# A change to a kernel

A Trainium2 kernel in raw Bass. Each change is traced through the code before it is run; then its result is given, and at the end why.

## The inputs

The reference program's inputs, by name, type and shape:

~~~text
x: float32 [12500, 256]
src: int32 [200000]
dst: int32 [200000]
edge_weight: float32 [200000]
L0_gnn_W: float32 [2, 4, 256, 32]
L0_gnn_b: float32 [2, 4, 32]
L0_gnn_att: float32 [1, 4, 64]
L0_gnn_scale: float32 [2, 4, 32]
L0_gnn_offset: float32 [2, 4, 32]
L1_gnn_W_msg: float32 [512, 256]
L1_gnn_b_msg: float32 [256]
L1_gnn_W_upd: float32 [512, 256]
L1_gnn_b_upd: float32 [256]
L1_gnn_gamma: float32 [256]
L1_gnn_beta: float32 [256]
~~~

## The kernel

This version passes the check below. Parts that the changes do not touch are left out, as marked.

~~~python
import concourse.bass as bass
from concourse import mybir
from contextlib import ExitStack
f32 = mybir.dt.float32
i32 = mybir.dt.int32
bf16 = mybir.dt.bfloat16
f16 = mybir.dt.float16
ALU = mybir.AluOpType
ACT = mybir.ActivationFunctionType
AX = mybir.AxisListType
N = 12500
E = 200000
NT = 98
NP = 49
LASTR = N - 97 * 128
NROW = NT * 128
# ... lines 17 to 20 left out
PERT = 17
LASTC = 12
NCH = 97 * PERT + LASTC
NG = -(-NCH // 4)
NC = 13
NH = 7
BL = 3
NB = 108
# ... lines 29 to 36 left out
PIECE = 5
NQ = 4
# ... lines 39 to 49 left out
C_ID, C_IO, C_LT, C_PID, C_TIL, C_DUMP, C_LIM = 0, 128, 256, 384, 385, 398, 400
# ... lines 51 to 71 left out
U_EDGE = {"u0": 13, "u1": 12}
U_ROOT = 2 + 16
U_NORM = 7 + U_ROOT
U_X1 = 11 + U_ROOT + U_NORM
U_MID = U_X1 + 2
U_FIN = 5 + 2 * U_NORM
TABS = [(kind, c0, min(c0 + 4, NC)) for kind in range(2) for c0 in range(0, NC, 4)]
# ... lines 79 to 87 stand in the diff
SHARED.update({"g_" + n: ("b_" + m, 2 * NP) for n, m in (("n1", "nm"), ("b1", "bn"), ("a1", "ag"))})
SHARED.update({f"f_g{g + 4}": (f"e_g{g}", 16 * ((NGA - g + 3) // 4)) for g in range(4)})
SHARED.update({"e_" + n: ("s_" + m, NB) for n, m in (("d", "val"), ("u", "u"), ("oh", "q"), ("it", "c"), ("mk", "oc"), ("ix", "od"), ("ti", "df"))})
# ... lines 91 to 97 stand in the diff
            e.wait_ge(sem, v)
    else:
        e.wait_ge(sem, v)
def drive(e, total, u, body, head=1, tail=0):
# ... lines 102 to 112 left out
            yield j, g - 8 * j
def tile_of(n):
    return min(n // PERT, NT - 1)
LAST_ROW = [min(2 * PERT * (p + 1), NCH) - 1 for p in range(NP)]
# ... lines 117 to 124 stand in the diff
    for p in range(NP):
        start, per = hurry.get(p, (steps, 1))
        for o in range(steps):
            g = first[p] + (o if o < start else start + (o - start) // per)
            at.setdefault(g, []).append((p, o))
# ... lines 130 to 136 stand in the diff
    return max(0, tile_of(min(4 * j + 3, NCH - 1)) // 2 + 1 - QL)
def dense(g, at):
    return at.get(g, ())
def sorting(body):
# ... lines 141 to 146 left out
def halves(g):
    return min(2 * g, -(-NCH // 2))
def gate(e, s):
    e.sem_inc(s, 1)
def known(j, *conditions):
    return isinstance(j, int) and any(f(j) for f in conditions)
def gnn(nc, x, xT, src, dst, ew, srcB, dstB, ewB, dst0, W0, b0, att, scale, offset, Wm, bm, Wu, bu, gam, bet, cst, out):
    ctx = ExitStack()
    with ctx:
# ... lines 156 to 158 left out
        def S(name):
            name = SHARED[name][0] if name in SHARED else name
            if name not in sems:
                sems[name] = ctx.enter_context(nc.semaphore("q_" + name))
            return sems[name]
        def base(name):
            return SHARED[name][1] if name in SHARED else 0
        def waitn(e, name, v):
            if not isinstance(v, int) or v > 0:
                e.wait_ge(S(name), v + base(name))
# ... lines 169 to 183 left out
        d_p = dram("d_p", (NROW, 256))
# ... lines 185 to 188 left out
        big = sb("big", [128, NT + 1, 256])
# ... lines 190 to 195 left out
        ident = c[:, C_ID:C_ID + 128]
# ... lines 197 to 207 left out
        wm = sb("wm", [128, 2, 512])
        wut = sb("wut", [128, 2, 256])
        bbt = sb("bbt", [128, 256])
        def carve(buf, start=0):
            at = [start]
            def take(*shape):
                n = 1
                for s in shape:
                    n *= s
                v = buf[:, at[0]:at[0] + n]
                at[0] += n
                assert at[0] <= buf.shape[1], at[0]
                if len(shape) == 1:
                    return v
                names = "abcd"[:len(shape)]
                return v.rearrange(f"p ({' '.join(names)}) -> p {' '.join(names)}",
                                   **{k: s for k, s in zip(names, shape)})
            return take
        PS = [ctx.enter_context(nc.psum_tensor(f"ps{i}", [128, 512], f32)) for i in range(8)]
# ... lines 227 to 232 left out
        def q4(ap):
            return ap.rearrange("p (a b) -> p a b", a=4)
        def q2(ap):
            return ap.rearrange("p (a b) -> p a b", a=2)
# ... lines 237 to 244 left out
        take = carve(scr[:, :])
# ... lines 246 to 248 left out
        flat = big[:, :, :].rearrange("p a b -> p (a b)")
        take = carve(flat)
# ... lines 251 to 270 left out
        take = carve(flat, 9856)
# ... lines 272 to 276 left out
        take = carve(flat)
# ... lines 278 to 281 left out
        take = carve(flat, 256)
# ... lines 283 to 286 left out
        take = carve(tabs[:, :])
# ... lines 288 to 290 left out
        take = carve(scr[:, :])
# ... lines 292 to 304 left out
        take = carve(A)
        padi = take(128).bitcast(i32)
        before = take(100)
        diag = take(100)
        thr, first, rows, part, lower, flag, wide, wlr = (take(1) for _ in range(8))
# ... lines 310 to 330 left out
        take = carve(A)
# ... lines 332 to 343 left out
        def FS(j):
            return q2(PS[1 + j % 2][:, 0:256])
        def SD(j):
            return PS[1 + j % 2][:, 256:264]
# ... lines 348 to 358 stand in the diff
        take = carve(scr[:, 0:4096])
        SW.append(take(PIECE, 256))
        OHW = [take(PIECE, 128) for _ in range(3)]
        IT = [take(128) for _ in range(3)]
        TI = take(NT, NQ).bitcast(i32)
        XR = scr[:, 4096:4608].rearrange("p (a b) -> p a b", a=2)
        XTQ = q4(w0[:, :, :].rearrange("p a b -> p (a b)"))
        def turn(H, ring):
# ... lines 367 to 372 stand in the diff
        GM, BB = attb[:, :], scb[:, :]
        take = carve(big[:, :, :].rearrange("p a b -> p (a b)"))
        uS = take(1600).bitcast(i32)
        uD = take(1600).bitcast(i32)
# ... lines 377 to 388 left out
        def sm(g, a, n):
            return small[:, g % 4, a:a + n]
# ... lines 391 to 399 left out
        def done(j, last, lag=0):
            return isinstance(j, int) and not 0 <= j - lag < last
        def AC(p):
            return q2(PS[4 + p % 2][:, :])
# ... lines 404 to 427 left out
        def _(e):
# ... lines 429 to 471 left out
            e.dma_start(wm[:, :, 0:256], Wm[0:256, :].rearrange("(k p) n -> p k n", p=128)).then_inc(s_w, 16)
            e.dma_start(wm[:, :, 256:512], Wm[256:512, :].rearrange("(k p) n -> p k n", p=128)).then_inc(s_w, 16)
# ... lines 474 to 514 left out
            for g in range(E_END):
# ... lines 516 to 528 left out
                for p, o in dense(g, AT_B):
# ... lines 530 to 536 left out
                    if o == 17:
                        waitn(e, "b_pq", pq(p, 0) + 1)
                        e.dma_start(pair(d_p, p), PB).then_inc(S("b_s3"), 16)
# ... lines 540 to 549 left out
            def spread(n):
                waitn(e, "f_ot", BL * (n - 1))
                r0, r1 = 4 * BL * n, min(4 * BL * (n + 1), NS)
                e.dma_start(LBC[n % 2][:, 0:(r1 - r0) * 128], d_loc[r0:r1, :].rearrange("(o a) b -> o (a b)", o=1).to_broadcast([128, (r1 - r0) * 128]))\
                 .then_inc(S(f"f_l{n % 2}"), 16)
            spread(0)
            for g in range(F_END):
                if g % BL == 0 and BL * (g // BL + 1) < NG:
# ... lines 558 to 572 stand in the diff
                        else:
                            e.dma_start(out[p * 256:p * 256 + 128, :], UH[p % 3][:, 0, :]).then_inc(S(f"g_st{p % 3}"), 16)
                            e.dma_start(out[p * 256 + 128:N, :], UH[p % 3][0:LASTR, 1, :]).then_inc(S(f"g_st{p % 3}"), 16)
            finished(e)
        @block.gpsimd
        def _(e):
# ... lines 579 to 587 left out
            e.indirect_dma_start(out=row_i[0:NT + 1, :], out_offset=None, in_=dst.rearrange("(p c) -> p c", p=125),
# ... lines 589 to 592 left out
            def sort(j):
                q = j - 8
                if 0 <= q < NB:
# ... lines 596 to 598 left out
                    e.indirect_dma_start(out=FWN[q % 2], out_offset=None, in_=d_ts[0:256 * (k + 1), :],
# ... lines 600 to 612 left out
                if 0 <= q < NB:
# ... lines 614 to 622 left out
                    e.tensor_scalar(EQ[q % 2][L], EQ[q % 2][L], 0.0, None, ALU.is_equal).then_inc(S("s_eq"), 1)
# ... lines 624 to 626 left out
                if 0 <= j - 7 < 2 * NC:
                    k, cc = (j - 7) // NC, (j - 7) % NC
                    t, d = ((dstF, gD.bitcast(i32)), (srcF, gS.bitcast(i32)))[k]
                    e.indirect_dma_start(out=d[:, cc, :], out_offset=None, in_=t,
# ... lines 631 to 634 left out
            def gath0(g):
# ... lines 636 to 638 left out
                e.indirect_dma_start(out=GB[g % 4].rearrange("p a b -> p (a b)"), out_offset=None, in_=runs_m,
# ... lines 640 to 642 left out
            stored_own(e)
            stored_p(e)
            waitn(e, "e_d", NGA)
# ... lines 646 to 654 stand in the diff
                finished(e)
                for u, v in ((uS, src), (uD, dst), (uW, ew)):
                    e.dma_start(u[0:LS, :], v.rearrange("(p c) -> p c", p=LS)).then_inc(S("u_l"), 16)
                e.dma_start(wm[:, :, 0:256], Wm[0:256, :].rearrange("(k p) n -> p k n", p=128)).then_inc(S("u_l"), 16)
                e.dma_start(wm[:, :, 256:512], Wm[256:512, :].rearrange("(k p) n -> p k n", p=128)).then_inc(S("u_l"), 16)
# ... lines 660 to 665 left out
                def edges(name, tables, acc):
                    def one(j, g, i):
                        waitn(e, name + "v", j * U_EDGE[name] + U_KEYS[name])
                        go(e)
                        for t, k, o in tables:
                            e.indirect_dma_start(out=o[0:LS, :], out_offset=None, in_=t,
# ... lines 672 to 674 left out
                        e.indirect_dma_start(out=acc, out_offset=bass.IndirectOffsetOnAxis(ap=uix[0:LS, :], axis=0),
# ... lines 676 to 679 left out
                def middle(j, g, i):
# ... lines 681 to 690 left out
                    e.dma_start(d_p[bass.ds(j * 128, 128), :], vPQ[:, 0:256]).then_inc(S("u_s"), 16)
# ... lines 692 to 694 left out
                edges("u1", ((d_p, uk2, uG), (d_q, uki, uQ)), acc1)
# ... lines 696 to 713 left out
        def _(e):
# ... lines 715 to 718 left out
            e.activation(tfp[L], doubled(tileA[L]), ACT.Copy).then_inc(S("s_pc"), 1)
            e.wait_ge(S("s_inw"), 32)
            e.activation(payp[L, :, 3], doubled(wB[L]), ACT.Copy).then_inc(S("s_pc"), 1)
            e.activation(payp[L, :, 1], doubled(tileA[L]), ACT.Copy, scale=128.0).then_inc(S("s_pc"), 1)
            def parts(j):
                if j == 1:
                    e.wait_ge(S("s_wr"), 1)
                    e.activation(payp[L, :, 4], doubled(wB[L]), ACT.Copy).then_inc(S("s_pc"), 1)
                if j == 2:
                    e.wait_ge(S("s_prep"), P_NODE)
                    e.activation(payp[L, :, 2], doubled(srB[L]), ACT.Relu, bias=1.0).then_inc(S("s_pc"), 1)
                if j == 3:
                    e.wait_ge(S("s_prep"), P_DST)
                    e.activation(payp[L, :, 0], doubled(dsB[L].bitcast(f32)), ACT.Copy).then_inc(S("s_pc"), 1)
                    e.wait_ge(S("s_wr"), 2)
                    e.activation(payp[L, :, 5], doubled(wB[L]), ACT.Copy).then_inc(S("s_pc"), 1)
                if j in (38, 42):
# ... lines 736 to 739 left out
                    e.activation(grid(locT[:, 0:n * 128], 128), gD[:, h * NH:h * NH + n, :], ACT.Copy).then_inc(S("lt"), 1)
            def block(n):
# ... lines 742 to 744 left out
                if kind == 0:
                    e.activation(tabN[:, c0 * 32:c1 * 32, :], v, ACT.Copy, scale=-1.0).then_inc(s_At, 1)
                else:
                    e.activation(tabS[:, c0 * 32:c1 * 32, :], v, ACT.Copy).then_inc(s_At, 1)
            def evict(q, k):
# ... lines 750 to 752 left out
                e.activation(MSG[q % 2][:, c0:c1, 0:FW], grid(PS[6 + (NE * q + k) % 2][:, 0:(c1 - c0) * FW], FW), ACT.Copy).then_inc(S("s_ev"), 1)
            def upright(q, k):
                waitn(e, "s_tr", 4 * q + k + 1)
                waitn(e, "s_ex", NE * (q - 1))
                n = min(4, PC - 4 * k)
                e.activation(SELT[q % 2][:, 4 * k:4 * k + n, :], q4(PS[4 + k % 2][:, :])[:, 0:n, :], ACT.Copy).then_inc(S("s_sel"), 1)
            def sort(j):
                x, r, l, b = j - 9, j - 8, j - 1, j - 2
                q = j - 3 - LAG
                if 0 <= q < NP:
                    waitn(e, "a_gm", q + 1)
                    waitn(e, f"a_sp{q % 3}", 16 * (q // 3))
                    e.activation(SPL[q % 3][:, :, 0:FW], TS[q % 4], ACT.Copy).then_inc(S("a_hi"), 1)
                q = j - 4 - LAG
                if 0 <= q < NP:
                    waitn(e, "a_r", q + 1)
                    e.activation(SPL[q % 3][:, :, FW:2 * FW], RS, ACT.Copy).then_inc(S("a_m"), 1)
# ... lines 770 to 773 left out
                if 0 <= b < NB:
# ... lines 775 to 777 left out
                    e.activation(TOTS[b % 2][0:NT, :], PS[b % 2][0:NT, 128:256], ACT.Copy).then_inc(S("s_ts"), 1)
# ... lines 779 to 782 left out
                if 0 <= l < NB:
                    waitn(e, "s_L", l + 1)
                    waitn(e, "s_L2", l - 1)
                    e.activation(LB[l % 2], PS[l % 2][:, 0:NT], ACT.Copy).then_inc(S("s_lb"), 1)
                if 0 <= x < NB:
                    evict(x, 2)
                if 0 <= b < NB:
                    waitn(e, "s_L2", b + 1)
                    waitn(e, "s_pr", b - 1)
                    e.activation(LB2[b % 2][L], PS[b % 2][L, 256:256 + NT], ACT.Copy).then_inc(S("s_l2"), 1)
# ... lines 793 to 795 left out
                if 0 <= k < NP:
# ... lines 797 to 799 left out
                    e.activation(TS[k % 4][:, :, 0:128], q2(PS[3][:, 256:512]), ACT.Relu).then_inc(S("a_re"), 1)
# ... lines 801 to 807 left out
                if 0 <= q < NB:
# ... lines 809 to 811 left out
                    e.activation(DD[q % 2], v[:, 0, :].unsqueeze(2).to_broadcast([128, COLS, 2]), ACT.Copy).then_inc(S("s_pt"), 1)
                    waitn(e, "s_id", 3 * (q - 3))
                    e.activation(PT[q % 4], v[:, 1:NPART, :], ACT.Copy).then_inc(S("s_pt"), 1)
# ... lines 815 to 822 left out
            def weigh(g):
                waitn(e, f"e_g{g % 4}", 16 * (g // 4 + 1))
                waitn(e, "e_d", g - 2)
                for s in range(PIECE):
                    v = GB[g % 4][:, s, :]
                    a = e.activation(SW[g % 3][:, s, 0:128], v[:, 0:128], ACT.Copy, scale=v[:, FW + 1:FW + 2])
# ... lines 829 to 838 left out
            def own(j, o):
                if o == 1:
                    waitn(e, "d_mm", j + 1)
                    e.activation(FS(j), FS(j), ACT.Relu).then_inc(S("d_re"), 1)
# ... lines 843 to 846 left out
                if o == 7:
                    waitn(e, "d_var", j + 1)
                    e.activation(SD(j), sm(j % 2, 56, 8), ACT.Sqrt).then_inc(S("d_sq"), 1)
            def node(p, o):
# ... lines 851 to 867 left out
                if o == 14:
# ... lines 869 to 871 left out
                    e.activation(XT1, q4(PS[3][:, :]), ACT.Copy).then_inc(S("b_xt"), 1)
                if o == 16:
                    waitn(e, "b_s3", 16 * p)
                    waitn(e, "b_mm", pq(p, 0) + 1)
# ... lines 876 to 882 stand in the diff
                for j, o in owned(g):
                    own(j, o)
                for p, o in dense(g, AT_B):
                    node(p, o)
# ... lines 887 to 941 stand in the diff
        def _(e):
            e.wait_ge(s_pad, 4)
            e.wait_ge(s_A, A_M)
# ... lines 945 to 949 left out
            def block(n):
# ... lines 951 to 953 left out
                for cc in range(c0, c1):
                    v = (gD, gS)[kind][:, cc, :]
                    m = e.transpose(PS[7][:, (cc - c0) * 128:(cc - c0 + 1) * 128], v, ident)
# ... lines 957 to 965 left out
            def expand(q, k):
                c0, c1 = EVS[k]
                waitn(e, "s_ev", NE * q + k - 1)
                for cc in range(c0, c1):
                    for i in range(3):
                        m = e.matmul(PS[6 + (NE * q + k) % 2][:, (cc - c0) * FW:(cc - c0 + 1) * FW], SELT[q % 2][:, cc, :],
                                     FWN[q % 2][:, i * FW:(i + 1) * FW], start=(i == 0), stop=(i == 2))
                m.then_inc(S("s_ex"), 1)
            def turned(q, k):
                waitn(e, "s_sel", 4 * q + k - 1)
                for cc in range(min(4, PC - 4 * k)):
                    m = e.matmul(PS[4 + k % 2][:, cc * 128:(cc + 1) * 128], OHD[q % 2][:, 4 * k + cc, :], idb, start=True, stop=True)
                m.then_inc(S("s_tr"), 1)
            def sort(j):
                x, r, l, b, f, q = j - 9, j - 8, j - 1, j - 2, j - 4, j - 6
                if 0 <= x < NB:
                    waitn(e, f"s_fw{x % 2}", 16 * (x // 2 + 1))
                    waitn(e, "s_sel", 4 * (x + 1))
                    expand(x, 0)
# ... lines 985 to 991 left out
                if 0 <= x < NB:
                    expand(x, 1)
# ... lines 994 to 1001 left out
                if 0 <= x < NB:
                    expand(x, 2)
# ... lines 1004 to 1021 left out
                if 0 <= x < NB:
                    expand(x, 3)
# ... lines 1024 to 1052 left out
            e.matmul(PS[0][0:NB, 128:128 + NT], NPC[0:NT, :], ident[0:NT, 0:NT], start=True, stop=True).then_inc(S("ip"), 1)
# ... lines 1054 to 1082 left out
            def node(p, o):
                if o == 13:
                    waitn(e, "b_pq", pq(p, 0))
                    waitn(e, "b_xt", p)
                    waitn(e, "b_nm", 2 * (p + 1))
                    for b in range(2):
                        for k in range(2):
                            m = e.transpose(PS[3][:, (2 * b + k) * 128:(2 * b + k + 1) * 128], XN[:, b, k * 128:(k + 1) * 128], ident)
                    m.then_inc(S("b_tr"), 1)
                if o == 15 or (o == 17 and p < QL):
                    n = (o - 15) // 2
                    waitn(e, "b_xt", p + 1)
                    waitn(e, "b_pq", pq(p, n))
                    for b in range(2):
                        v = PS[3][:, b * 256:b * 256 + 256]
                        for k in range(2):
                            m = e.matmul(v, XT1[:, 2 * b + k, :], wm[:, k, n * 256:n * 256 + 256], start=(k == 0), stop=(n == k == 1))
# ... lines 1100 to 1102 left out
            def edge0(g):
# ... lines 1104 to 1113 left out
                for s in range(PIECE):
                    first, end = (i == s == 0), (i == NQ - 1 and s == PIECE - 1)
                    m = e.matmul(AC(p)[:, h, :], OHW[g % 3][:, s, :], SW[g % 3][:, s, :], start=first, stop=end)
                m.then_inc(S("e_d"), 1)
            for g in range(E_END):
                if g < NGA:
                    edge0(g)
                for j, o in owned(g):
                    own(j, o)
                for p, o in dense(g, AT_B):
# ... lines 1124 to 1187 stand in the diff
                        waitn(e, name + "v", j * U_EDGE[name] + 1)
                        e.transpose(PS[0][0:LS, 0:LS], ukf[0:LS, :].to_broadcast([LS, LS]), ident[0:LS, 0:LS])\
                         .then_inc(S(name + "p"), 1)
                        waitn(e, name + "v", j * U_EDGE[name] + U_EDGE[name] - 1)
# ... lines 1192 to 1196 left out
                def middle(j, g, i):
                    waitn(e, "umv", j * U_MID + U_X1)
                    for k in range(2):
                        m = e.transpose(PS[2][:, k * 128:(k + 1) * 128], vN[:, k * 128:(k + 1) * 128], ident)
                    m.then_inc(S("ump"), 1)
                    waitn(e, "umv", j * U_MID + U_MID - 1)
                    for k in range(2):
                        e.matmul(PS[3][:, :], vT[:, k * 128:(k + 1) * 128], wm[:, k, :], start=(k == 0), stop=False)
# ... lines 1205 to 1208 left out
                def final(j, g, i):
                    waitn(e, "u_m", 32 * (NT + 1 + j))
                    for k in range(2):
                        e.transpose(PS[4][:, k * 128:(k + 1) * 128], vX[:, k * 128:(k + 1) * 128], ident)
                    for k in range(2):
                        m = e.transpose(PS[4][:, (2 + k) * 128:(3 + k) * 128], vA[:, k * 128:(k + 1) * 128], ident)
# ... lines 1215 to 1222 left out
        def _(e):
# ... lines 1224 to 1235 left out
            A1(e.tensor_scalar(thr, c[:, C_PID:C_PID + 1], 128.0, None, ALU.mult))
            P1(e.tensor_copy(utb, ltri))
            P1(e.tensor_copy(id16, ident))
            P1(e.tensor_copy(idb, ident))
            P1(e.tensor_scalar(sel, c[:, C_PID:C_PID + 1].to_broadcast([128, 128]), 127.0, None, ALU.is_equal))
# ... lines 1241 to 1243 left out
            P1(e.tensor_scalar(t5, c[:, C_PID:C_PID + 1], float(PIECE), None, ALU.mult))
# ... lines 1245 to 1255 left out
            A1(e.tensor_copy(first[0:125, :], dst_i[0:125, 0:1]))
            A1(e.tensor_scalar(before[0:125, :], c[0:125, C_IO:C_IO + 100], 128.0, first[0:125, :], ALU.mult, ALU.is_gt))
# ... lines 1258 to 1324 left out
            def sort(j):
# ... lines 1326 to 1334 left out
                if j < NB:
                    waitn(e, "s_L", j - 3)
                    waitn(e, "s_pr", j - 3)
                    e.tensor_tensor(twos(OHS[j % 4][L]), iotaH[L, :].rearrange("p (n t) -> p n t", t=2).unsqueeze(1).to_broadcast(b49),
                                    tfp[L, j * COLS:(j + 1) * COLS, :].unsqueeze(2).to_broadcast(b49), ALU.is_equal).then_inc(S("s_oh"), 1)
# ... lines 1340 to 1351 left out
                if 0 <= d < NB:
                    waitn(e, "s_pt", 2 * d + 1)
                    waitn(e, "s_tr", 4 * (d - 1))
                    e.tensor_tensor(twos(OHD[d % 2]), iotaB.rearrange("p (n t) -> p n t", t=2).unsqueeze(1).to_broadcast(b128),
                                    DD[d % 2][:, 0:PC].unsqueeze(2).to_broadcast(b128), ALU.is_equal).then_inc(S("s_od"), 1)
# ... lines 1357 to 1360 left out
                if 0 <= q < NB:
# ... lines 1362 to 1366 left out
                    e.tensor_tensor(twos(OHR[q % 2][L]), iotaB[L, :].rearrange("p (n t) -> p n t", t=2).unsqueeze(1).to_broadcast(b64),
                                    QD[L].unsqueeze(2).to_broadcast(b64), ALU.is_equal).then_inc(S("s_or"), 1)
# ... lines 1369 to 1372 left out
                if 0 <= q < NB:
                    waitn(e, "s_c", q + 1)
                    waitn(e, "s_val", q)
                    e.tensor_tensor(twos(OHC[L]), ngc[L, :].rearrange("p (n t) -> p n t", t=2).unsqueeze(1).to_broadcast(b8),
                                    CD[L].unsqueeze(2).to_broadcast(b8), ALU.is_equal).then_inc(S("s_oc"), 1)
# ... lines 1378 to 1381 left out
                if 0 <= k < NP:
                    waitn(e, "a_gm", k - 3)
                    waitn(e, "a_u", k + 1)
                    e.tensor_reduce(bh(sm(k, 0, 8)), h4(UN), AX.X, ALU.add).then_inc(S("a_ar"), 1)
# ... lines 1386 to 1476 left out
            def ready(g):
# ... lines 1478 to 1481 left out
                e.tensor_tensor(OHW[g % 3], IT[t % 3].unsqueeze(1).to_broadcast(b5), v[:, :, FW].unsqueeze(2).to_broadcast(b5),
                                ALU.is_equal).then_inc(S("e_oh"), 1)
# ... lines 1484 to 1496 left out
            def own(j, o):
# ... lines 1498 to 1504 left out
                if o == 3:
                    waitn(e, "d_hs", j + 1)
                    e.tensor_scalar(sm(j % 2, 40, 8), so(j, 32, 8), 1.0 / 32, None, ALU.mult).then_inc(S("d_me"), 1)
                    waitn(e, "d_ar", j + 1)
                    e.tensor_scalar(sm(j % 2, 16, 8), so(j, 0, 8), 0.2, None, ALU.mult).then_inc(S("d_lk"), 1)
                if o == 4:
                    waitn(e, "d_lk", j + 1)
                    e.tensor_tensor(ats[:, 2 * j:2 * j + 2, :], bh(sm(j % 2, 16, 8)), bh(so(j, 0, 8)), ALU.max).then_inc(S("d_as"), 1)
# ... lines 1513 to 1515 left out
                if o == 6:
# ... lines 1517 to 1519 left out
                    e.tensor_scalar(sm(j % 2, 56, 8), so(j, 48, 8), 1.0 / 32, 1e-9, ALU.mult, ALU.add).then_inc(S("d_var"), 1)
                if o == 8:
                    waitn(e, "d_sq", j + 1)
                    e.reciprocal(sm(j % 2, 72, 8), SD(j)).then_inc(S("d_rc"), 1)
                    waitn(e, "d_rc", j + 1)
                    e.tensor_tensor(h4(FS(j)), h4(FS(j)), bh(sm(j % 2, 72, 8)).unsqueeze(3).to_broadcast(hb), ALU.mult).then_inc(S("d_z"), 1)
# ... lines 1526 to 1535 left out
            def node(p, o):
                acc = AC(p)
                if o == 0:
# ... lines 1539 to 1541 left out
                    e.tensor_tensor(h4(YB), h4(acc[:, :, 0:128]), ats[:, 2 * p:2 * p + 2, :].unsqueeze(3).to_broadcast(hb), ALU.mult)\
# ... lines 1543 to 1545 left out
                    e.tensor_tensor(VV, YB, acc[:, :, 128:256], ALU.add).then_inc(S("b_v"), 1)
# ... lines 1547 to 1571 left out
                if o == 8:
# ... lines 1573 to 1576 left out
                    for b in range(2):
                        e.bn_stats(sb2(p, 80 + 6 * b, 6), x1[:, b, :]).then_inc(S("b_bn"), 1)
# ... lines 1579 to 1601 left out
            waitn(e, "b_pq", pq(NP, 0))
            e.wait_ge(s_At, len(TABS))
            stored_b(e)
            def fits(j):
# ... lines 1606 to 1658 stand in the diff
            L = slice(0, LS)
            def slow():
                e.wait_ge(S("u_l"), 96)
                def counted(name, j, per):
                    at = [0]
                    def U(ins):
                        at[0] += 1
                        ins.then_inc(S(name), 1)
                        waitn(e, name, j * per + at[0])
                        go(e)
                    return U, at
# ... lines 1670 to 1677 left out
                def norm(U, buf, to, n, eps):
# ... lines 1679 to 1691 left out
                    U(e.tensor_tensor(heads(to), heads(vC), wide(v4), ALU.mult))
                def edges(name, key, other):
                    def one(j, g, i):
                        U, at = counted(name + "v", j, U_EDGE[name])
# ... lines 1696 to 1702 left out
                        assert at[0] == U_KEYS[name]
                        waitn(e, name + "p", 2 * j + 1)
                        go(e)
                        U(e.tensor_tensor(uE[L, 0:LS], PS[0][L, 0:LS], ukf[L].to_broadcast([LS, LS]), ALU.is_equal))
# ... lines 1707 to 1723 left out
                        assert at[0] == U_EDGE[name], at
                    looped(e, 1600, one)
                edges("u0", uS, uD)
                def middle(j, g, i):
                    U, at = counted("umv", j, U_MID)
# ... lines 1729 to 1757 left out
                def final(j, g, i):
                    U, at = counted("ufv", j, U_FIN)
# ... lines 1760 to 1816 left out
~~~

## The check

Each version is built for the chip and then run in the instruction-level simulator with its race detector on. The run must end, and the outputs must be finite and agree with the reference within bounds. A version can fail by a data race, a semaphore race, a deadlock, NaN or inf, wrong values, a read of memory that it has not written, or a refusal by the build. The simulator fills memory that was never written with NaN and refuses most reads of bytes that still belong to an earlier tile.

## Change 1, to the kernel above

~~~diff
--- before.py
+++ after.py
@@ -79,9 +79,9 @@
 SHARED = {"b_" + n: ("s_" + m, NB) for n, m in (("hs", "oh"), ("me", "pr"), ("mm", "rk"), ("rc", "L"), ("rv", "F"), ("s2", "lb"), ("sc", "eq"),
                                                 ("sq", "or"), ("var", "tot"), ("xc", "ts"), ("z", "L2"), ("y", "l2"))}
 SHARED.update({"d_xt" + g: ("a_xt" + g, 16 * (13 if g == "0" else 12)) for g in "012"})
-SHARED.update({"f_" + n: ("d_" + m, NP) for n, m in (("oh", "ar"), ("m", "hs"), ("acc", "me"), ("ag", "xc"), ("qe", "rv"),
+SHARED.update({"f_" + n: ("d_" + m, NP) for n, m in (("oh", "ar"), ("m", "hs"), ("acc", "me"), ("pe", "rv"),
                                                      ("ot", "s2"), ("re", "sc"), ("sq", "z"))})
-SHARED.update({"g_" + n: ("d_" + m, NP) for n, m in (("re", "re"), ("at", "lk"), ("tr", "u"), ("mm", "mm"), ("sq", "sq"), ("add", "x"),
+SHARED.update({"g_" + n: ("d_" + m, NP) for n, m in (("re", "re"), ("at", "lk"), ("sq", "sq"), ("add", "x"),
                                                      ("r1", "rc"), ("v1", "var"))})
 SHARED.update({"g_gm": ("a_gm", NP)})
 SHARED.update({"g_" + n: ("b_" + n, NP) for n in ("rn", "sr", "r2", "v2")})
@@ -91,7 +91,7 @@
 SHARED.update({"u0v": ("s_id", 3 * NB), "u1v": ("s_pt", 2 * NB), "ufv": ("s_cn", NB), "u0g": ("s_fw0", 8 * NB), "u1g": ("s_fw1", 8 * NB)})
 SHARED.update({"ump": ("u0p", 2 * 1600), "u1p": ("s_val", NB + NGA), "ufp": ("ip", 3), "umv": ("tb", T_DONE), "u_w": ("u_l", 96)})
 SHARED.update({"b_tr": ("a_mm", NP), "b_xt": ("a_hi", NP), "b_x": ("a_lo", NP), "b_xb": ("a_r", NP), "b_pq": ("a_m", NP)})
-SHARED.update({"g_qm": ("s_tr", 4 * NB), "g_qc": ("s_sel", 4 * NB), "g_xq": ("tab", 16 * 8)})
+SHARED.update({"g_qc": ("s_sel", 4 * NB), "g_xq": ("tab", 16 * 8)})
 def wait(e, sem, v):
     if isinstance(v, int):
         if v > 0:
@@ -117,8 +117,9 @@
 FIRST_B = [8 * p + 12 for p in range(NP)]
 B_STEPS = 22
 E_END = FIRST_B[NP - 1] + B_STEPS
-FIRST_F = [n // 4 + 3 for n in LAST_ROW]
-F_STEPS = 19
+SKEW = 4
+FIRST_F = [n // 4 + SKEW for n in LAST_ROW]
+F_STEPS = 21
 F_END = FIRST_F[NP - 1] + F_STEPS
 def placed(first, steps, hurry):
     at = {}
@@ -130,7 +131,14 @@
     return at
 AT_B = placed(FIRST_B, B_STEPS, {NP - 5: (14, 2), NP - 4: (8, 2), NP - 3: (0, 2), NP - 2: (0, 3)})
 QL = 4
-AT_F = placed(FIRST_F, F_STEPS, {NP - 4: (8, 2), NP - 3: (0, 2), NP - 2: (0, 3)})
+QR = 6
+GR = 16
+AT_F = placed(FIRST_F, F_STEPS, {NP - 2: (10, 2)})
+O_TR, O_MM, O_Q = 3, 6, 9
+def signals():
+    busy = [g < NG + SKEW or any(o in (O_TR, O_MM) or (o == O_Q and p + QL < NP) for p, o in AT_F.get(g, ())) for g in range(F_END)]
+    return [sum(busy[:g + 1]) for g in range(F_END)]
+PE_STEP = signals()
 def pq(p, n):
     return p + min(p, QL) + n
 def ahead(j):
@@ -348,11 +356,9 @@
         def so(g, a, n):
             return PS[0][:, 128 + 80 * (g % 4) + a:128 + 80 * (g % 4) + a + n]
         take = carve(A)
-        G1 = [take(4, 256) for _ in range(8)]
         OH1 = [take(4, 128) for _ in range(4)]
         LBC = [b16(take(BL * 256)) for _ in range(2)]
         take = carve(scr[:, 0:4096])
-        OT1 = [take(4, 128) for _ in range(2)]
         UH = [take(2, 256) for _ in range(3)]
         AT = take(4, 128)
         XTL = [take(4, 128) for _ in range(2)]
@@ -367,6 +373,11 @@
             return ring[H % len(ring)]
         QB = PS[0:3] + PS[5:7]
         SB = PS[3:5]
+        take = carve(flat)
+        QP = [take(2, 256) for _ in range(QR)]
+        SM = [take(2, 256) for _ in range(2)]
+        G1 = [take(4, 256) for _ in range(GR)]
+        OT1 = [take(4, 128) for _ in range(4)]
         PG = PS[7]
         WU = q4(wm[:, :, :].rearrange("p a b -> p (a b)"))
         WUB = wm[:, :, 0:256]
@@ -558,15 +569,18 @@
                     spread(g // BL + 1)
                 for p, o in dense(g, AT_F):
                     if o == 0:
-                        waitn(e, "g_mm", p - 1)
+                        if p >= 2:
+                            waitn(e, "f_pe", PE_STEP[FIRST_F[p - 2] + O_MM])
                         e.dma_start(XTL[p % 2].rearrange("p a b -> p (a b)"), d_y[p * 128:(p + 1) * 128, :]).then_inc(S(f"g_in{p % 2}"), 16)
+                    if o == 2:
                         if p + QL < NP:
-                            waitn(e, "g_qm", p)
+                            if p >= 1:
+                                waitn(e, "f_pe", PE_STEP[FIRST_F[p - 1] + O_Q])
                             e.dma_start(XTQ.rearrange("p a b -> p (a b)"), d_y[(p + QL) * 128:(p + QL + 1) * 128, :]).then_inc(S("g_xq"), 16)
-                    if o == 8:
+                    if o == 10:
                         waitn(e, "g_add", p)
                         e.dma_start(XR, pair(d_x1, p)).then_inc(S("g_x"), 16)
-                    if o == 18:
+                    if o == 20:
                         waitn(e, "g_n2", 2 * (p + 1))
                         if p < NP - 1:
                             e.dma_start(pair(out, p), UH[p % 3]).then_inc(S(f"g_st{p % 3}"), 16)
@@ -646,9 +660,11 @@
             waitn(e, "d_x", NP)
             e.wait_ge(s_At, len(TABS))
             def gath(j, g, i):
-                waitn(e, "f_ag", 2 * (j - 7))
+                waitn(e, "f_m", 2 * (j - 7))
+                if j >= GR:
+                    waitn(e, "f_pe", PE_STEP[j - GR + SKEW])
                 for k in range(min(4, NCH - 4 * j)):
-                    e.indirect_dma_start(out=G1[j % 8][:, k, :], out_offset=None, in_=d_p,
+                    e.indirect_dma_start(out=G1[j % GR][:, k, :], out_offset=None, in_=d_p,
                                          in_offset=bass.IndirectOffsetOnAxis(ap=tabS[:, j, k:k + 1], axis=0)).then_inc(S(f"f_g{j % 8}"), 16)
             drive(e, NG, 4, gath)
             def slow():
@@ -876,7 +892,7 @@
                     e.activation(PB, q2(PS[3][:, :]), ACT.Copy).then_inc(S("b_pq"), 1)
                 if o == 18 and p < QL:
                     waitn(e, "b_mm", pq(p, 1) + 1)
-                    e.activation(big[:, 2 * p:2 * p + 2, :], q2(PS[3][:, :]), ACT.Copy).then_inc(S("b_pq"), 1)
+                    e.activation(QP[p], q2(PS[3][:, :]), ACT.Copy).then_inc(S("b_pq"), 1)
             for g in range(E_END):
                 if g < NGA:
                     edge0(g)
@@ -887,55 +903,59 @@
             stored_b(e)
             e.wait_ge(s_At, len(TABS))
             def onehot(j):
-                waitn(e, "f_ag", 2 * (j - 3))
+                if j >= 4:
+                    waitn(e, "f_pe", PE_STEP[j - 4 + SKEW])
                 for k in range(min(4, NCH - 4 * j)):
                     s = e.activation(OH1[j % 4][:, k, :], iota, ACT.Square, bias=tabN[:, j, k:k + 1])
                 s.then_inc(S("f_sq"), 1)
                 waitn(e, "f_sq", j + 1)
                 v = OH1[j % 4][:, 0:min(4, NCH - 4 * j), :]
                 e.activation(v, v, ACT.Relu, scale=-1.0, bias=1.0).then_inc(S("f_oh"), 1)
-            onehot(0)
             def node1(p, o):
                 u = UH[p % 3]
                 if o == 0:
-                    waitn(e, "f_ag", LAST_ROW[p] // 2 + 1)
-                    e.activation(big[:, 2 * p:2 * p + 2, :], q2(SB[p % 2][:, :]), ACT.Copy).then_inc(S("g_sc"), 1)
-                if o == 2:
-                    waitn(e, "g_mm", p)
-                    waitn(e, "g_tr", p + 1)
-                    e.activation(AT, q4(PG[:, :]), ACT.Copy).then_inc(S("g_at"), 1)
-                if o == 4:
+                    if p >= 2:
+                        waitn(e, "f_pe", PE_STEP[FIRST_F[p - 2] + O_TR])
+                    waitn(e, "f_pe", PE_STEP[FIRST_F[p]])
+                    e.activation(SM[p % 2], q2(SB[p % 2][:, :]), ACT.Copy).then_inc(S("g_sc"), 1)
+                if o == O_TR:
+                    if p >= 1:
+                        waitn(e, "f_pe", PE_STEP[FIRST_F[p - 1] + O_MM])
+                    waitn(e, "f_pe", PE_STEP[FIRST_F[p] + O_TR])
+                    e.activation(AT, q4(SB[p % 2][:, :]), ACT.Copy).then_inc(S("g_at"), 1)
+                if o == O_MM:
                     waitn(e, f"g_st{p % 3}", 16 * (p // 3))
-                    waitn(e, "g_mm", p + 1)
-                    e.activation(u, q2(PG[:, :]), ACT.Relu).then_inc(S("g_re"), 1)
-                if o == 8:
+                    waitn(e, "f_pe", PE_STEP[FIRST_F[p] + O_MM])
+                    e.activation(u, q2(SB[p % 2][:, :]), ACT.Relu).then_inc(S("g_re"), 1)
+                if o == O_Q and p + QL < NP:
+                    if p + QL >= QR:
+                        waitn(e, "f_pe", PE_STEP[LAST_ROW[p + QL - QR] // 4])
+                    waitn(e, "f_pe", PE_STEP[FIRST_F[p] + O_Q])
+                    e.activation(QP[(p + QL) % QR], q2(PG[:, :]), ACT.Copy).then_inc(S("g_qc"), 1)
+                if o == 10:
                     waitn(e, "g_v1", p + 1)
                     e.activation(sm(p, 100, 2), sm(p, 98, 2), ACT.Sqrt).then_inc(S("g_sq"), 1)
-                    q = p + QL
-                    if q < NP:
-                        waitn(e, "g_qm", p + 1)
-                        e.activation(big[:, 2 * q:2 * q + 2, :], q2(PG[:, :]), ACT.Copy).then_inc(S("g_qc"), 1)
-                if o == 10:
+                if o == 12:
                     waitn(e, "g_a1", 2 * (p + 1))
                     waitn(e, "g_rn", p + 1)
                     for b in range(2):
                         e.activation(u[:, b, :], u[:, b, :], ACT.Identity,
                                      bias=sm(p, 104 + b, 1), scale=sm(p, 102 + b, 1)).then_inc(S("g_n1"), 1)
-                if o == 15:
+                if o == 17:
                     waitn(e, "g_v2", p + 1)
                     e.activation(sm(p, 50, 2), sm(p, 48, 2), ACT.Sqrt).then_inc(S("g_sr"), 1)
-                if o == 17:
+                if o == 19:
                     waitn(e, "g_rm", p + 1)
                     for b in range(2):
                         e.activation(u[:, b, :], u[:, b, :], ACT.Identity,
                                      bias=sm(p, 54 + b, 1), scale=sm(p, 52 + b, 1)).then_inc(S("g_n2"), 1)
             for g in range(F_END):
-                if g + 1 < NG:
-                    onehot(g + 1)
+                if 1 <= g < NG + 1:
+                    onehot(g - 1)
                 for p, o in dense(g, AT_F):
                     node1(p, o)
                 if g < NG:
-                    v = G1[g % 8][:, 0:min(4, NCH - 4 * g), :]
+                    v = G1[g % GR][:, 0:min(4, NCH - 4 * g), :]
                     waitn(e, "f_m", halves(g + 1))
                     e.activation(v, v, ACT.Relu).then_inc(S("f_re"), 1)
         @block.tensor
@@ -1124,64 +1144,62 @@
                     node(p, o)
             waitn(e, "b_pq", pq(NP, 0))
             e.wait_ge(s_At, len(TABS))
-            def edge1(j):
-                if 2 <= j < NG + 2:
-                    waitn(e, "f_re", j - 1)
-                    waitn(e, "f_oh", j - 1)
-                    for n in range(4 * (j - 2), min(4 * (j - 1), NCH)):
-                        t, k = tile_of(n), n % 4
-                        first, end = (n == PERT * t), (n == NCH - 1 or tile_of(n + 1) > t)
-                        if first and t % 2 == 0:
-                            waitn(e, "g_sc", t // 2 - 1)
-                        m = e.matmul(SB[t // 2 % 2][:, t % 2 * 256:t % 2 * 256 + 256], OH1[(j - 2) % 4][:, k, :],
-                                     G1[(j - 2) % 8][:, k, :], start=first, stop=end)
-                        if n % 2 == 1 or n == NCH - 1:
-                            m.then_inc(S("f_ag"), 1)
-                if j < NG:
-                    waitn(e, "f_ot", j + 1)
-                    waitn(e, "g_qc", ahead(j))
-                    for n in range(4 * j, min(4 * j + 4, NCH)):
-                        k, H = n % 4, n // 2
-                        if n % 2 == 0:
-                            waitn(e, "f_m", H - 4)
-                        m = e.matmul(turn(H, QB)[:, n % 2 * 256:n % 2 * 256 + 256], OT1[j % 2][:, k, :],
-                                     big[:, tile_of(n), :], start=True, stop=True)
-                        if n % 2 == 1 or n == NCH - 1:
-                            m.then_inc(S("f_qe"), 1)
+            def sums(j):
+                waitn(e, "f_re", j + 1)
+                waitn(e, "f_oh", j + 1)
+                for n in range(4 * j, min(4 * j + 4, NCH)):
+                    t, k = tile_of(n), n % 4
+                    first, end = (n == PERT * t), (n == NCH - 1 or tile_of(n + 1) > t)
+                    if first and t % 2 == 0:
+                        waitn(e, "g_re", t // 2 - 1)
+                    m = e.matmul(SB[t // 2 % 2][:, t % 2 * 256:t % 2 * 256 + 256], OH1[j % 4][:, k, :], G1[j % GR][:, k, :], start=first, stop=end)
+                return m
+            def expand(j):
+                waitn(e, "f_ot", j + 1)
+                waitn(e, "g_qc", ahead(j))
+                for n in range(4 * j, min(4 * j + 4, NCH)):
+                    k, H, t = n % 4, n // 2, tile_of(n)
+                    if n % 2 == 0:
+                        waitn(e, "f_m", H - len(QB) + 1)
+                    m = e.matmul(turn(H, QB)[:, n % 2 * 256:n % 2 * 256 + 256], OT1[j % 4][:, k, :], QP[t // 2 % QR][:, t % 2, :],
+                                 start=True, stop=True)
+                return m
             def node1(p, o):
-                if o == 1:
-                    waitn(e, "g_re", p)
-                    waitn(e, "g_qc", min(p, NP - QL))
+                if o == O_TR:
                     waitn(e, "g_sc", p + 1)
                     for b in range(2):
                         for k in range(2):
-                            m = e.transpose(PG[:, (2 * b + k) * 128:(2 * b + k + 1) * 128], big[:, 2 * p + b, k * 128:(k + 1) * 128], ident)
-                    m.then_inc(S("g_tr"), 1)
-                if o == 3:
+                            m = e.transpose(SB[p % 2][:, (2 * b + k) * 128:(2 * b + k + 1) * 128], SM[p % 2][:, b, k * 128:(k + 1) * 128], ident)
+                if o == O_MM:
                     waitn(e, "g_at", p + 1)
                     if p == 0:
                         e.wait_ge(s_w, 16 * 8)
                     waitn(e, f"g_in{p % 2}", 16 * (p // 2 + 1))
                     for b in range(2):
-                        v = PG[:, b * 256:(b + 1) * 256]
+                        v = SB[p % 2][:, b * 256:(b + 1) * 256]
                         for k in range(2):
                             e.matmul(v, XTL[p % 2][:, 2 * b + k, :], wut[:, k, :], start=(k == 0), stop=False)
                         for k in range(2):
                             e.matmul(v, AT[:, 2 * b + k, :], WUB[:, k, :], start=False, stop=False)
                         m = bias(v, 2)
-                    m.then_inc(S("g_mm"), 1)
-                if o in (6, 7) and p + QL < NP:
-                    b = o - 6
-                    waitn(e, "g_re", p + 1)
+                if o == O_Q:
+                    waitn(e, "g_qc", p)
                     waitn(e, "g_xq", 16 * (p + 1))
-                    for k in range(2):
-                        m = e.matmul(PG[:, b * 256:(b + 1) * 256], XTQ[:, 2 * b + k, :], wm[:, k, 256:512], start=(k == 0), stop=(k == 1))
-                    if b == 1:
-                        m.then_inc(S("g_qm"), 1)
+                    for b in range(2):
+                        for k in range(2):
+                            m = e.matmul(PG[:, b * 256:(b + 1) * 256], XTQ[:, 2 * b + k, :], wm[:, k, 256:512], start=(k == 0), stop=(k == 1))
+                return m
             for g in range(F_END):
-                edge1(g)
+                last = None
+                if 0 <= g - SKEW < NG:
+                    last = sums(g - SKEW)
                 for p, o in dense(g, AT_F):
-                    node1(p, o)
+                    if o in (O_TR, O_MM) or (o == O_Q and p + QL < NP):
+                        last = node1(p, o)
+                if g < NG:
+                    last = expand(g)
+                if last is not None:
+                    last.then_inc(S("f_pe"), 1)
             def slow():
                 def edges(name):
                     def one(j, g, i):
@@ -1606,53 +1624,55 @@
                 b = j // BL
                 if j % BL == 0:
                     waitn(e, f"f_l{b % 2}", 16 * (b // 2 + 1))
-                waitn(e, "f_qe", 2 * (j - 1))
-                e.tensor_scalar(OT1[j % 2].rearrange("p a b -> p (a b)"), LBC[b % 2][:, (j % BL) * 512:(j % BL + 1) * 512], c[:, C_PID:C_PID + 1], None, ALU.is_equal)\
+                if j >= 4:
+                    waitn(e, "f_pe", PE_STEP[j - 4])
+                e.tensor_scalar(OT1[j % 4].rearrange("p a b -> p (a b)"), LBC[b % 2][:, (j % BL) * 512:(j % BL + 1) * 512], c[:, C_PID:C_PID + 1], None, ALU.is_equal)\
                  .then_inc(S("f_ot"), 1)
             fits(0)
+            fits(1)
             def message(j):
                 if j < NG:
                     n = min(4, NCH - 4 * j)
                     waitn(e, f"f_g{j % 8}", 64 * (j // 8) + 16 * n)
+                    waitn(e, "f_pe", PE_STEP[j])
                     for h in range(0, n, 2):
                         w = min(2, n - h)
                         H = 2 * j + h // 2
-                        waitn(e, "f_qe", H + 1)
-                        v = G1[j % 8][:, h:h + w, :]
+                        v = G1[j % GR][:, h:h + w, :]
                         e.tensor_tensor(v, v, q2(turn(H, QB)[:, :])[:, 0:w, :], ALU.add).then_inc(S("f_m"), 1)
             def node1(p, o):
                 u = UH[p % 3]
-                if o in (6, 13):
-                    waitn(e, "g_re" if o == 6 else "g_add", p + 1)
+                if o in (8, 15):
+                    waitn(e, "g_re" if o == 8 else "g_add", p + 1)
                     for b in range(2):
-                        e.bn_stats(sm(p, 80 + 6 * b if o == 6 else 6 * b, 6), u[:, b, :]).then_inc(S("g_b1" if o == 6 else "g_b2"), 1)
-                if o in (7, 14):
-                    at, frm, to, n = (92, 80, 98, "1") if o == 7 else (12, 0, 48, "2")
+                        e.bn_stats(sm(p, 80 + 6 * b if o == 8 else 6 * b, 6), u[:, b, :]).then_inc(S("g_b1" if o == 8 else "g_b2"), 1)
+                if o in (9, 16):
+                    at, frm, to, n = (92, 80, 98, "1") if o == 9 else (12, 0, 48, "2")
                     waitn(e, "g_b" + n, 2 * (p + 1))
                     for b in range(2):
                         e.bn_aggr(sm(p, at + 2 * b, 2), sm(p, frm + 6 * b, 6)).then_inc(S("g_a" + n), 1)
                     waitn(e, "g_a" + n, 2 * (p + 1))
                     e.tensor_scalar(sm(p, to, 2), sm(p, at, 4).rearrange("p (b t) -> p b t", t=2)[:, :, 1], 1e-5, None,
                                     ALU.add).then_inc(S("g_v" + n), 1)
-                if o in (9, 16):
-                    at, sq, rc, rn, names = (92, 100, 102, 104, ("g_sq", "g_r1", "g_rn")) if o == 9 else (12, 50, 52, 54, ("g_sr", "g_r2", "g_rm"))
+                if o in (11, 18):
+                    at, sq, rc, rn, names = (92, 100, 102, 104, ("g_sq", "g_r1", "g_rn")) if o == 11 else (12, 50, 52, 54, ("g_sr", "g_r2", "g_rm"))
                     waitn(e, names[0], p + 1)
                     e.reciprocal(sm(p, rc, 2), sm(p, sq, 2)).then_inc(S(names[1]), 1)
                     waitn(e, names[1], p + 1)
                     e.scalar_tensor_tensor(sm(p, rn, 2), sm(p, at, 4).rearrange("p (b t) -> p b t", t=2)[:, :, 0], -1.0,
                                            sm(p, rc, 2), ALU.mult, ALU.mult).then_inc(S(names[2]), 1)
-                if o == 11:
+                if o == 13:
                     if p == 0:
                         e.wait_ge(s_w, 16 * 8)
                     waitn(e, "g_n1", 2 * (p + 1))
                     e.tensor_tensor(u, u, bc2(GM), ALU.mult).then_inc(S("g_gm"), 1)
-                if o == 12:
+                if o == 14:
                     e.wait_ge(S("g_x"), 16 * (p + 1))
                     waitn(e, "g_gm", p + 1)
                     e.tensor_tensor(u, u, XR, ALU.add).then_inc(S("g_add"), 1)
             for g in range(F_END):
-                if g + 1 < NG:
-                    fits(g + 1)
+                if g + 2 < NG:
+                    fits(g + 2)
                 for p, o in dense(g, AT_F):
                     node1(p, o)
                 message(g)
~~~

### Trace

1. The hunks in order.
   - SHARED: `f_ag`, `f_qe`, `g_tr`, `g_mm` and `g_qm` go. `f_pe` takes the base of `d_rv`, 49.
   - Schedule: SKEW 4, F_STEPS 21, a new hurry entry, QR 6, GR 16, `PE_STEP`.
   - Buffers: G1 (now 16 deep), OT1 (now 4 deep), QP and SM sit in `flat`. OH1 and LBC slide down in A, and UH, AT and XTL slide down in scr.
   - Sync: XTL, XTQ, XR and output stores wait on `f_pe` or on later steps.
   - GpSimd: `gath` has a 16-slot ring.
   - ACT: QP, SM and the one-hots get new buffers or waits; AT and UH read SB instead of PG.
   - PE: `sums` lags by 4, `expand` feeds QB, and there is one increment per step.
   - DVE: `fits` runs two ahead, `message` waits on `f_pe`, node steps are renumbered.

2. Numbers. NCH = 97·17+12 = 1661 and NG = 416. LAST_ROW is 33, 67, ..., 1631, 1660. FIRST_F is 12, 20, 29, ..., 403 (p=46), 411 (p=47), 419 (p=48). F_END = 440. Node 47 from o=10 runs two steps per g: o=10 at 421, o=20 at 426. Node 48 ends at 439, inside the range.

3. Does `PE_STEP` match the real increments? `busy` is true for g < 420. On PE, `expand(g)` runs for g < 416 and `sums(g-4)` for g 4..419, so `last` is set for each. After that only p=48 remains: O_TR at 422 and O_MM at 425. O_Q is excluded by `p + QL < NP` in both places. PE_STEP[g] = g+1 up to 419, then 421 at 422 and 422 at 425. Counts agree. The single increment sits on the last matmul of the step. The Trainium skill's TensorE page says matmuls complete in program order, so it covers the whole step.

4. Can the shared semaphore `d_rv` mislead a wait? Every `f_pe` wait needs at least 49+1, while the `d_rv` phase supplies 49. PE begins only after `waitn(e, "b_pq", pq(NP, 0))`. The former `f_qe` base was the same 49, and `f_pe` has one incrementing engine. The lines that produce `d_rv` are left out. No ambiguity is visible.

5. Space in `flat`, 99·256 = 25344 elements: QP 3072, SM to 4096, G1 16·1024 to 20480, OT1 to 22528. It fits. QP[p] for p < 4 is the same range as the old `big[:, 2 * p:2 * p + 2, :]`, so the B-phase write and first F reads agree.

6. SB banks PS[3] and PS[4] now carry sums, transposes and the update matmul.
   - For p=0: sums end at PE g=12. ACT o=0 waits PE_STEP[12] and copies to SM[0].
   - PE O_TR at 15 waits `g_sc` 1 and writes PS[3]. ACT copies AT after PE_STEP[15].
   - PE O_MM at 18 waits `g_at` 1 and overwrites PS[3]. ACT relu waits PE_STEP[18].
   - Pair 2 starts with chunk 68, j=17, g=21, and waits `g_re` ≥ 1, which is node 0's relu.
   
   In general pair P starts at least 8 steps after FIRST_F[P-2], while the relu is at +6, so PE has already issued what the relu needs. Pair P+1 uses the other bank. No collision.

7. Does start=True in a shared bank clear an open group? The PSUM page says first_mm clears written-bits over the whole 2 KiB bank. In `sums` the even tile finishes before the odd tile starts. In O_MM, b=0 receives its bias before b=1 starts. Transposes and `expand` accumulate nothing. PG finishes b=0 before b=1. Values survive.

8. QB has five banks: H waits `f_m` ≥ H-4, so half H-5 has been consumed. At g the strictest wait is 2g-3, supplied by message g-2, which contributes up to 2g-2. DVE then needs PE_STEP[g-2], already issued. No cycle, and different banks during overlap.

9. QP ring. Node p writes QP[(p+4)%6] after PE_STEP[LAST_ROW[p-2]//4], the last expand of the pair previously there. For p=2 this is slot 0 after step 8. Readers wait `g_qc` ≥ ahead(j): pair 4 needs node 0, written around g=21, and its first chunk 136 is at g=34. At the end, pair 48 needs 45, exactly the nodes with p+4 < 49. PG is rewritten only after `g_qc` p.

10. G1 ring. Gather j ≥ 16 waits PE_STEP[j-12], the step that runs sums(j-16). Those sums waited for `f_re`, hence for the DVE add too. The completion semaphores remain eight: does gather j mix with j-8? `f_m` ≥ 2(j-7) means message j-8 has already passed its full-count wait. At j=415, n=1 and the target is 64·51+16. Is `j >= GR` safe if j is symbolic? The passing `G1[j % 8]` indexed a Python list and formed a semaphore name from `j % 8`; both demand an integer.

11. OH1: onehot(j) waits PE_STEP[j], the step of sums(j-4), and ACT runs it at g=j+1. sums(j) is at j+4. OT1: fits(j) waits PE_STEP[j-4], the expand that read its slot. fits(0), fits(1) precede the loop and fits(g+2) ends at 415. LBC spread n waits `f_ot` ≥ 3(n-1), covering block n-2. fits(3b) runs at DVE g=3b-2 while spread(b) is issued at sync g=3b-3. Both close.

12. Node buffers. SM waits O_TR of p-2. AT waits O_MM of p-1. XTL waits O_MM of p-2. XTQ waits O_Q of p-1, earlier than FIRST_F[p]+2 by at least one step. UH[p%3] waits the store of p-3, issued at o=20 about 11 steps earlier. `sm` has four slots for at most three live nodes. XR at o=10 waits node p-1's add at o=14, at least four steps earlier.

13. Deadlock at the compressed tail? Node 47: DVE o=11 at 421 feeds ACT 12 at 422, which feeds DVE 13 at 422. ACT 17 at 424 takes DVE 16 at 424, DVE 18 and ACT 19 are at 425, and the store is at 426. Each of these dependences goes to an earlier o, and p ascends alike on each engine. Nothing waits forward. ACT's node waits on PE_STEP[g] come before its Relu(g), while PE step g needs only Relu(g-4).

14. Do moved buffers overwrite live B-phase data? G1 writes start after `e_d` NGA, `stored_p`, `d_x` and `s_At`. OT1 and OH1 follow `b_pq` (or ACT's own work), `stored_b` and `s_At`. In scr, the old E buffers SW and OHW feed matmuls whose results feed the last `b_pq`. LBC sits at A[2048:3584] and its first slot is filled by `spread(0)`, whose preceding sync waits are left out, as are the B-phase layouts of A. Sync has waited on the last `b_pq` for the `d_p` store; whether its earlier stores out of A are also awaited cannot be seen.

15. Weighing. Every printed ring, bank and count closes. The riskiest new access is the transposes and update matmul in the live SB banks, closed by `waitn(e, "g_re", t // 2 - 1)`. The residual risk is the shifted LBC or G1 landing on a buffer whose last DMA read is not ordered, in left-out lines. A pass is the forecast; a data race there would be the first alternative.

Verdict before the run: it passes the check (chance of passing: 77 in 100).

### Result

The version passed the check. It also gave the right result on a Trainium2 chip.

## Why change 1 passed

A near version failed with a data race:

~~~text
PsumBankConflict: PSUM bank conflict (core 0): Activation READ(ps3) and the earlier PE WRITE(ps3) both use PSUM bank 3, partitions 0-31, and nothing orders them: the earlier instruction is PE instruction #16036 and engine Activation is only synchronized with PE instructions through #16024.
Prior Instruction I-46911 :  PE Matmult out=[dt.float32@ps3_set+256:[[512, 128], [1, 256]]] in=[dt.float32@big_set+11008:[[25344, 128], [1, 256]], dt.float32@arena_set+1408:[[12160, 128], [1, 128]]] start_tensor_calc=False stop_tensor_calc=False tile_size=(128, 128) tile_position=(0, 0) 
[cut]
~~~

From that version to this one (the hunks that bear on the fault; one other is left out):

~~~diff
--- before.py
+++ after.py
@@ -136,6 +136,4 @@
 AT_F = placed(FIRST_F, F_STEPS, {NP - 2: (10, 2)})
 O_TR, O_MM, O_Q = 3, 6, 9
-def tiles_at(g):
-    return [t for t in range(NT) if (min(PERT * (t + 1), NCH) - 1) // 4 + SKEW == g]
 def signals():
     busy = [g < NG + SKEW or any(o in (O_TR, O_MM) or (o == O_Q and p + QL < NP) for p, o in AT_F.get(g, ())) for g in range(F_END)]
@@ -374,6 +372,6 @@
         def turn(H, ring):
             return ring[H % len(ring)]
-        QB = PS[0:3] + PS[4:7]
-        SB = PS[3]
+        QB = PS[0:3] + PS[5:7]
+        SB = PS[3:5]
         take = carve(flat)
         QP = [take(2, 256) for _ in range(QR)]
@@ -914,20 +912,20 @@
                 v = OH1[j % 4][:, 0:min(4, NCH - 4 * j), :]
                 e.activation(v, v, ACT.Relu, scale=-1.0, bias=1.0).then_inc(S("f_oh"), 1)
-            def summed(t, g):
-                if t >= 4:
-                    waitn(e, "f_pe", PE_STEP[FIRST_F[t // 2 - 2] + O_TR])
-                waitn(e, "f_pe", PE_STEP[g])
-                e.activation(SM[t // 2 % 2][:, t % 2, :], SB[:, t % 2 * 256:t % 2 * 256 + 256], ACT.Copy).then_inc(S("g_sc"), 1)
             def node1(p, o):
                 u = UH[p % 3]
+                if o == 0:
+                    if p >= 2:
+                        waitn(e, "f_pe", PE_STEP[FIRST_F[p - 2] + O_TR])
+                    waitn(e, "f_pe", PE_STEP[FIRST_F[p]])
+                    e.activation(SM[p % 2], q2(SB[p % 2][:, :]), ACT.Copy).then_inc(S("g_sc"), 1)
                 if o == O_TR:
                     if p >= 1:
                         waitn(e, "f_pe", PE_STEP[FIRST_F[p - 1] + O_MM])
                     waitn(e, "f_pe", PE_STEP[FIRST_F[p] + O_TR])
-                    e.activation(AT, q4(PG[:, :]), ACT.Copy).then_inc(S("g_at"), 1)
+                    e.activation(AT, q4(SB[p % 2][:, :]), ACT.Copy).then_inc(S("g_at"), 1)
                 if o == O_MM:
                     waitn(e, f"g_st{p % 3}", 16 * (p // 3))
                     waitn(e, "f_pe", PE_STEP[FIRST_F[p] + O_MM])
-                    e.activation(u, q2(PG[:, :]), ACT.Relu).then_inc(S("g_re"), 1)
+                    e.activation(u, q2(SB[p % 2][:, :]), ACT.Relu).then_inc(S("g_re"), 1)
                 if o == O_Q and p + QL < NP:
                     if p + QL >= QR:
@@ -955,6 +953,4 @@
                 if 1 <= g < NG + 1:
                     onehot(g - 1)
-                for t in tiles_at(g):
-                    summed(t, g)
                 for p, o in dense(g, AT_F):
                     node1(p, o)
@@ -1155,7 +1151,7 @@
                     t, k = tile_of(n), n % 4
                     first, end = (n == PERT * t), (n == NCH - 1 or tile_of(n + 1) > t)
-                    if first:
-                        waitn(e, "g_sc", t - 1)
-                    m = e.matmul(SB[:, t % 2 * 256:t % 2 * 256 + 256], OH1[j % 4][:, k, :], G1[j % GR][:, k, :], start=first, stop=end)
+                    if first and t % 2 == 0:
+                        waitn(e, "g_re", t // 2 - 1)
+                    m = e.matmul(SB[t // 2 % 2][:, t % 2 * 256:t % 2 * 256 + 256], OH1[j % 4][:, k, :], G1[j % GR][:, k, :], start=first, stop=end)
                 return m
             def expand(j):
@@ -1171,10 +1167,8 @@
             def node1(p, o):
                 if o == O_TR:
-                    waitn(e, "g_qc", min(p, NP - QL))
-                    waitn(e, "g_re", p)
-                    waitn(e, "g_sc", 2 * p + 2)
+                    waitn(e, "g_sc", p + 1)
                     for b in range(2):
                         for k in range(2):
-                            m = e.transpose(PG[:, (2 * b + k) * 128:(2 * b + k + 1) * 128], SM[p % 2][:, b, k * 128:(k + 1) * 128], ident)
+                            m = e.transpose(SB[p % 2][:, (2 * b + k) * 128:(2 * b + k + 1) * 128], SM[p % 2][:, b, k * 128:(k + 1) * 128], ident)
                 if o == O_MM:
                     waitn(e, "g_at", p + 1)
@@ -1183,5 +1177,5 @@
                     waitn(e, f"g_in{p % 2}", 16 * (p // 2 + 1))
                     for b in range(2):
-                        v = PG[:, b * 256:(b + 1) * 256]
+                        v = SB[p % 2][:, b * 256:(b + 1) * 256]
                         for k in range(2):
                             e.matmul(v, XTL[p % 2][:, 2 * b + k, :], wut[:, k, :], start=(k == 0), stop=False)
~~~

The likeliest break is the accumulator bank. PE keeps summing while Activation copies a finished sum out. The PSUM skill page and the message agree on the rule: two engines must not use one bank × quadrant unordered, even at different columns.

Here `SB = PS[3:5]` gives consecutive pairs of tiles different banks. Activation first reads a pair's bank at o=0, after `PE_STEP[FIRST_F[p]]`, when both halves are summed. The next pair goes to the other bank. Transposes and the update matmul reuse the bank, so `waitn(e, "g_re", t // 2 - 1)` holds pair P until node P-2's relu has read it. Pair 2 starts at g=21; node 0's relu is placed at g=18.

The near version had `SB = PS[3]`, copied each tile through `summed`, and let tile t start on `waitn(e, "g_sc", t - 1)`, so with tile t-1 uncopied. Its prior write is `ps3_set+256`, an odd tile's half. The operands `arena_set+1408` and `big_set+11008` decode to OH1 slot 2 and G1 slot 6, both k=3: chunk 27 of tile 1 if j=6, at g=10. The Activation read is then likely tile 0's copy, which waited only for step 8. Eight matmuls of step 9 and four of step 10 match 16024 to 16036. A column split does not separate the engines; the bank split does.

The trace in hindsight. The forecast was right. Step 6 decided it: it followed both banks through sum, copy, transpose, update and relu, and closed reuse with the `g_re` wait and "Pair P+1 uses the other bank". It did not spell out that an even tile is never read while its odd partner is being summed; the o=0 wait it quoted gives that. Recounted: FIRST_F 12, 20, 29, 403, 411, 419, F_END 440, PE_STEP 420, 421, 422, 22528 of 25344 elements, and pair starts nine steps after FIRST_F[P-2], within "at least 8". Steps 4 and 14 rested partly on left-out lines, the producers on `d_rv` and earlier reads of A; the pass shows no race there in the run.

To carry over. When PE goes on accumulating while another engine copies finished sums out, check that the reader's bank is not the bank of the next sum, since disjoint columns of one bank do not separate them. Then check that the wait before bank reuse covers the last reader, here the relu and not the first copy.
